# A change to a kernel

A Trainium2 kernel in Tile for eight cores. Each change is traced through the code before it is run; then its result is given, and at the end why.

## The inputs

From the reference program:

~~~python
kernel_name = 'mk_prb_d1_jaxref_r8_d39e0a'
~~~

The reference program's inputs, by name, type and shape, before any split over the cores:

~~~text
L0_attn_x: bfloat16 [4, 1024, 128]
L0_attn_w_qkv: bfloat16 [384, 128]
L0_attn_w_proj: bfloat16 [128, 128]
L0_attn_b_proj: bfloat16 [128]
L0_attn_rpe_q_table: bfloat16 [16, 8, 63]
L0_attn_rpe_k_table: bfloat16 [16, 8, 63]
L0_attn_rpe_v_table: bfloat16 [16, 63, 8]
L0_ffn_gate_w: bfloat16 [64, 128]
L0_ffn_gate_b: bfloat16 [64]
L0_ffn_w1: bfloat16 [64, 88, 128]
L0_ffn_w2: bfloat16 [64, 128, 88]
L0_ffn_w3: bfloat16 [64, 88, 128]
L0_ffn_ws1: bfloat16 [176, 128]
L0_ffn_ws2: bfloat16 [128, 176]
L0_ffn_ws3: bfloat16 [176, 128]
~~~

## The kernel

This version passes the check below. Parts that the changes do not touch are left out, as marked.

~~~python
import numpy as np
import concourse.bass as bass
import concourse.tile as tile
from concourse import mybir
BF = mybir.dt.bfloat16
F32 = mybir.dt.float32
I32 = mybir.dt.int32
U32 = mybir.dt.uint32
ACTF = mybir.ActivationFunctionType
ALU = mybir.AluOpType
AX = mybir.AxisListType
SCALE = 8 ** -0.5
# ... lines 13 to 36 left out
def kernel(tc, ins, outs):
    nc = tc.nc
    V, S, G, T, Y = nc.vector, nc.scalar, nc.gpsimd, nc.tensor, nc.sync
# ... lines 40 to 43 left out
    def mm(o, l, r, start=False):
        T.matmul(o, lhsT=l, rhs=r, start=start, stop=True, skip_group_check=True)
# ... lines 46 to 48 left out
    def flat(t):
        return t[:].rearrange("p a b -> p (a b)")
# ... lines 51 to 58 left out
    ):
        def bank(shape=(128, 512), name="bk"):
            return PM.tile(list(shape), F32, name=name, tag="m")
        xt = C.tile([128, 8, 128], BF, name="xt")
        Y.dma_start(out=xt[:, 0:4], in_=x[bass.ds(pid * 512, 512), :].rearrange("(p t) c -> p t c", t=4))
        S.dma_start(out=xt[:, 4:8], in_=x[bass.ds((pid // 2) * 1024 + (1 - half) * 512, 512), :].rearrange("(p t) c -> p t c", t=4))
        wqkv = C.tile([128, 3, 128], BF, name="wqkv")
        Y.dma_start(out=wqkv[:], in_=ins["L0_attn_w_qkv"][:, :].rearrange("(a p) c -> p a c", p=128))
        rk_in = C.tile([128, 63], BF, name="rk_in")
        S.dma_start(out=rk_in[:], in_=ins["L0_attn_rpe_k_table"][:, :, :].rearrange("h d m -> (h d) m"))
# ... lines 69 to 78 left out
        gb = C.tile([128, 64], BF, name="gb")
# ... lines 80 to 85 left out
        w1_in = C.tile([88, 8, 128], BF, name="w1_in")
        w3_in = C.tile([88, 8, 128], BF, name="w3_in")
        w2_in = C.tile([128, 8, 88], BF, name="w2_in")
        def late_loads():
# ... lines 90 to 97 left out
        def iota(shape, pattern, base, cm, name, dt=F32):
            t_ = C.tile(shape, dt, name=name)
            G.iota(t_[:], pattern, base=base, channel_multiplier=cm, allow_small_or_imprecise_dtypes=True)
            return t_
# ... lines 102 to 110 left out
        def dummies(n):
            pw = bank()
            for _ in range(n):
                mm(pw[:], warm[:, 0:128], warm[:], start=True)
        iopi = iota([128, 1], [[0, 1]], 0, 1, "iopi", I32)
        iop = iota([128, 1], [[0, 1]], 0, 1, "iop")
        iof = iota([128, 128], [[1, 128]], 0, 0, "iof")
        odd_tab = iota([128, 8], [[0, 4], [1, 2]], 0, 0, "odd_tab")
        pid_tab = iota([128, 8], [[1, 8]], 0, 0, "pid_tab")
        rtab = C.tile([128, 5, 32], F32, name="rtab")
        G.memset(rtab[:], 0.0)
        G.memset(rtab[:, 0, 10:13], 1.0)
        G.memset(rtab[:, 1:4:2, 0:8], 1.0)
        G.memset(rtab[:, 1, 10:11], 1.0)
        G.memset(rtab[:, 2, 8:9], 1.0)
        G.memset(rtab[:, 3, 11:12], 1.0)
        G.memset(rtab[:, 4, 9:10], 1.0)
# ... lines 128 to 134 stand in the diff
        zero(tk_p)
        G.memset(vvs[:, 0:4].rearrange("p a b c -> p (a b c)").bitcast(F32), ones2)
        G.memset(vvs[:, 8:11].rearrange("p a b c -> p (a b c)").bitcast(F32), ones2)
        kds = [C.tile([128, 4, 34, 32], BF, name=f"kd{i}") for i in range(2)]
        qds = [C.tile([128, 4, 512], BF, name=f"qd{i}") for i in range(2)]
        zero(kds[0])
        pv = PB.tile([16, 320, 8], BF, name="pv", tag="big", bufs=1)
        G.memset(pv[:].rearrange("h u d -> h (u d)").bitcast(U32), 0)
# ... lines 143 to 149 stand in the diff
                zero(arr[nm], V)
            onesr = C.tile([1, 128], BF, name="onesr")
            V.memset(onesr[:], 1.0)
            ones16 = C.tile([16, 1], BF, name="ones16")
# ... lines 154 to 157 left out
            V.tensor_scalar(natp[:], iop[:], -2.0, 127.0, op0=ALU.mult, op1=ALU.add)
            V.tensor_scalar(odd[:, 1:2], odd[:, 0:1], -1.0, 1.0, op0=ALU.mult, op1=ALU.add)
            is_odd, is_even = odd[:, 0:1], odd[:, 1:2]
            V.scalar_tensor_tensor(natp[:], natp[:], is_odd, iop[:], op0=ALU.mult, op1=ALU.add)
            pint = C.tile([128, 4], I32, name="pint")
            for j, (op_, val) in enumerate(((ALU.bitwise_and, 31), (ALU.arith_shift_right, 3), (ALU.bitwise_and, 7), (ALU.bitwise_and, 63))):
                V.tensor_scalar(pint[:, j:j + 1], iopi[:], val, None, op0=op_)
            perm = C.tile([128, 128], BF, name="perm")
            V.tensor_scalar(perm[:], iof[:], natp[:], None, op0=ALU.is_equal)
            pf = C.tile([128, 4], F32, name="pf")
            V.tensor_copy(pf[:], pint[:])
            r31, pdiv8, pmod8, pmod64 = (pf[:, j:j + 1] for j in range(4))
            ident = C.tile([128, 128], BF, name="ident")
            V.tensor_scalar(ident[:], iof[:], iop[:], None, op0=ALU.is_equal)
# ... lines 172 to 178 stand in the diff
                        fill.pop(0)()
                yi = C.tile([128, n], I32, name=name + "_yi")
                V.tensor_scalar(yi[:], va.bitcast(I32), 1, None, op0=ALU.logical_shift_right)
                other()
# ... lines 183 to 200 stand in the diff
                    V.bn_stats(st[:, t], src[t])
                for t in range(n):
# ... lines 203 to 209 stand in the diff
            def eff1(nm, src):
                blend[nm] = C.tile([128, 63], F32, name=nm + "_t")
                V.tensor_scalar(blend[nm][:], src[:], is_even, None, op0=ALU.mult)
            def eff2(nm, src, dst):
                V.scalar_tensor_tensor(dst[:], src[:, ::-1], is_odd, blend[nm][:], op0=ALU.mult, op1=ALU.add)
            def arow(nm, row, tab, m):
                V.tensor_scalar(arr[nm][:, :, row], hm[:], tab[:, m:m + 1], SCALE, op0=ALU.mult, op1=ALU.mult)
            oh32 = C.tile([128, 32], F32, name="oh32")
            rtmp = C.tile([128, 5, 32], F32, name="rtmp")
            rowi = C.tile([128, 5], F32, name="rowi")
            fill = [
# ... lines 221 to 231 stand in the diff
            for t in (4, 5, 6):
# ... lines 233 to 277 stand in the diff
        q8 = C.tile([128, 512], BF, name="q8", tag="sE")
        tq_d = D.tile([8, 16, 320], BF, name="tq_d")
        tk_d = D.tile([8, 16, 288], BF, name="tk_d")
        mask16 = C.tile([128, 512], BF, name="mask16")
        sel = C.tile([128, 32], BF, name="sel")
        def near_k():
            p_ = bank()
            mm(p_[:], wT[:, 1], xnT[:, 0:512], start=True)
            V.tensor_copy(k8[:, 0:512], p_[:])
            p_ = bank()
            mm(p_[:], wT[:, 1], xnT[:, 512:1024], start=True)
            S.copy(k8[:, 512:1024], p_[:])
            Y.dma_start(out=k8_d[:].rearrange("d h n -> h d n"), in_=k8[:, 0:544])
        def near_q():
# ... lines 292 to 295 left out
        def near_tables():
# ... lines 297 to 308 left out
        def expand(g, masks=True):
            krep = PB.tile([128, 4, 544], BF, name="krep", bufs=1)
            qrep = PB.tile([128, 4, 512], BF, name="qrep", bufs=1)
            tqs[g] = PB.tile([128, 4, 320], BF, name="tqx", bufs=2)
            tks[g] = PB.tile([128, 4, 288], BF, name="tkx", bufs=2)
            for dst, d_, n, step in ((krep, k8_d, 544, 0), (qrep, q8_d, 512, 0), (tks[g], tk_d, 288, 1), (tqs[g], tq_d, 320, 1)):
                a = d_[:]
                m = 4 * n - 16 * step
                src = bass.AP(a.tensor, a.offset + 4 * g * n, [[step, 16], [16 * n, 8], [1, m]])
                Y.dma_start(out=flat(dst)[:, 0:m], in_=src)
            E["krep", g], E["qrep", g] = krep, qrep
        def mask_k(g):
            kd, krep = kds[g % 2], E["krep", g]
            V.tensor_tensor(kd[:, :, :, 0:16], krep[:].rearrange("p h (b l) -> p h b l", l=16), mask16[:, 0:16].unsqueeze(1).unsqueeze(1).to_broadcast([128, 4, 34, 16]), op=ALU.mult)
        def mask_q(g):
            qd, qrep = qds[g % 2], E["qrep", g]
            V.tensor_tensor(qd[:], qrep[:], mask16[:].unsqueeze(1).to_broadcast([128, 4, 512]), op=ALU.mult)
        rvt = C.tile([1, 2, 128], F32, name="rvt")
        rvrow = C.tile([1, 2, 128], BF, name="rvrow")
        def value_rows():
            V.tensor_scalar(rvt[:], rvn[:, ::-1], is_even[:1], None, op0=ALU.mult)
            V.scalar_tensor_tensor(rvrow[:], rvn[:], is_odd[:1], rvt[:], op0=ALU.mult, op1=ALU.add)
        def values(side, J0, n):
            p_ = bank((128, 4, 128))
            for k_ in range(n):
                J = J0 + k_
                mm(p_[:, k_], xnT[:, J * 128:J * 128 + 128], wT[:, 2], start=(k_ == 0))
                mm(p_[:, k_], onesr[:], rvrow[:, side])
            i = VIDX[(side, J0)]
# ... lines 338 to 346 stand in the diff
            G.tensor_tensor(pv[:, 287:317], rv[:, 1:31], rv[:, 0:1].to_broadcast([16, 30, 8]), op=ALU.subtract)
            Y.dma_start(out=pv_d[:], in_=pv[:])
            for i in range(2):
                zero(bts[i])
            zero(kds[1])
        def load_tv(g):
            a = pv_d[:]
            tvs[g] = PB.tile([128, 4, 190, 8], BF, name="tvx", bufs=2)
            src = bass.AP(a.tensor, a.offset + 4 * g * 320 * 8, [[8, 128], [320 * 8, 4], [1, 190 * 8]])
            Y.dma_start(out=tvs[g][:].rearrange("p h u d -> p h (u d)"), in_=src)
        pidf = C.tile([128, 1], F32, name="pidf")
# ... lines 358 to 370 stand in the diff
        def scores(items, ps):
            uns = [units_of_bank(b) for b, h in items]
            for n in range(4):
                for k_, (b, h) in enumerate(items):
                    if n < len(uns[k_]):
                        J, it, nit, col, side = uns[k_][n]
                        g, r = h // 4, 32 * (h % 4)
                        mm(ps[:, k_, col:col + 128 * nit], kA[g][r:r + 32, J * 128:J * 128 + 128], qA[g][r:r + 32, side, it * 128:(it + nit) * 128], start=(n == 0))
        def op(grp, n, o, l, r, start=False):
            return (grp, max(n, 60), lambda: mm(o, l, r, start=start))
        def near_ops(b, h, ps):
# ... lines 382 to 384 left out
            hh = h % 4
            p4 = ps.rearrange("p (j c) -> p j c", c=128)
            qh = qds[(h // 4) % 2][:, hh].rearrange("p (t c l) -> p t c l", c=8, l=16)
            ops = []
# ... lines 389 to 414 left out
        def value_ops(b, h, pr, av, started):
            ops = []
# ... lines 417 to 421 left out
        def table_ops(h, P, te):
            t4 = te[:].rearrange("p (t c) -> p t c", c=128)
            P0, P1, P2 = (p_.rearrange("p (j c) -> p j c", c=128) for p_ in P)
            ops = []
            def part(cb, lo, t0, nt, src, first=False):
                for grp in range(4):
                    l = tvs[h // 4][:, h % 4, lo + 4 * grp:lo + 4 * grp + 4, :].rearrange("p u d -> p (u d)")
                    ops.append(op(grp, 16 * nt, t4[32 * grp:32 * grp + 32, t0:t0 + nt, 16 * cb:16 * cb + 16], l, src[:, 0:nt, 16 * cb:16 * cb + 16], start=first))
            for cb in range(8):
                part(cb, 112 - 16 * cb, 0, 4, P0, cb == 0)
            for cb in (6, 7):
                part(cb, 240 - 16 * cb, 0, 4, P1)
            for cb in (0, 1):
                part(cb, 174 - 16 * cb, 1, 3, P2)
            return ops
        def run_ops(ops):
            queues = [[o for o in ops if o[0] == grp] for grp in range(4)]
            at, t_ = [0] * 4, [0] * 4
            while True:
                live = [grp for grp in range(4) if at[grp] < len(queues[grp])]
                if not live:
                    break
                grp = min(live, key=lambda k_: (t_[k_], k_))
                _, cost, call = queues[grp][at[grp]]
# ... lines 446 to 451 stand in the diff
            a3 = at[:].rearrange("p (n r) -> p n r", r=32)
            rec = W.tile([128, 16], F32, name="rec", bufs=2)
            V.reciprocal(rec[:], a3[:, :, 8])
            bt = bts[g % 2]
            V.tensor_tensor(bt[:, :, 0:8], a3[:, :, 0:8], rec[:].unsqueeze(2).to_broadcast([128, 16, 8]), op=ALU.mult)
            V.transpose(oT[g][:, 0], flat(bt))
# ... lines 458 to 469 stand in the diff
                if pos < len(items):
                    big = SIZES[step % len(SIZES)]
                    chunk = items[pos:pos + big]
                    n = len(chunk)
                    pos += n
                    ps = PS.tile([128, big, 512], F32, name=f"s{big}", tag=f"s{big}", bufs=1)
                    scores(chunk, ps)
                    for k_, (b, h) in enumerate(chunk):
                        ops += near_ops(b, h, ps[:, k_])
                    near_n = len(ops)
# ... lines 480 to 486 stand in the diff
                    fresh = chunk
                for due, h, tm in [e for e in sels if e[0] <= step]:
                    g, r = h // 4, 32 * (h % 4)
                    ops.append(op(h % 4, 512, avs[g][r:r + 32, :], sel[:], tm[:]))
                    tables[g] -= 1
                sels = [e for e in sels if e[0] > step]
                count = 0
                masks = []
                while ready and count < 5:
                    b, h = ready[0]
                    g = h // 4
                    if g not in avs:
                        if any(k_ not in done_groups for k_ in avs):
                            break
                        avs[g] = PAV.tile([128, 512], F32, name="av")
                    ready.pop(0)
                    count += 1
                    left[g] -= 1
                    ops += value_ops(b, h, prob[(b, h)], avs[g], started)
# ... lines 506 to 515 stand in the diff
                    sels.append((step + 2, h, tm))
                for g in groups:
                    if g in avs and g not in done_groups and left[g] == 0 and tables[g] == 0:
                        finish_group(g, avs[g])
                        done_groups.append(g)
                todo.append(fresh)
                if len(todo) >= (2 if step > 3 else 9):
                    while len(todo) > 1:
                        ready += todo.pop(0)
# ... lines 525 to 533 stand in the diff
        cum_d = D.tile([8, 8, 512], BF, name="cum_d")
        def softmax64(pl, n, name):
            mx = C.tile([128, n], F32, name=name + "_mx")
            V.tensor_reduce(mx[:], pl, axis=AX.X, op=ALU.max)
            sc = C.tile([128, n, 64], F32, name=name + "_sc", tag="sI")
            V.tensor_tensor(sc[:], pl, mx[:].unsqueeze(2).to_broadcast([128, n, 64]), op=ALU.subtract)
            S.activation(sc[:], sc[:], ACTF.Exp)
            sm = C.tile([128, n], F32, name=name + "_sm")
            V.tensor_reduce(sm[:], sc[:], axis=AX.X, op=ALU.add)
            V.reciprocal(sm[:], sm[:])
            return sc, sm
        def gate1b():
            p_ = bank()
            mm(p_[:, 0:64], gw_in[:], ident[:64, :64], start=True)
            V.tensor_copy(gwT[:], p_[:, 0:64])
            pg = bank((128, 4, 128))
            for t in range(4):
                mm(pg[:, t], E["xn32", t][:], ident32[:], start=(t == 0))
            V.tensor_copy(gx[:].rearrange("p (q t) -> p q t", t=4), pg[:].rearrange("p t q -> p q t"))
            G.tensor_copy(gxb[:], gx[:])
        def gate2a():
            pl = bank((128, 4, 64))
            for t in range(4):
                mm(pl[:, t], gx[:, t * 128:t * 128 + 128], gwT[:], start=(t == 0))
            sc, sm = softmax64(pl[:], 4, "gate")
# ... lines 559 to 568 stand in the diff
            pc = bank((64, 4, 128))
            for t in range(4):
                mm(pc[:, t], msel[:, t], upper[:], start=(t == 0))
            cum = C.tile([64, 512], BF, name="cum", tag="sE")
            V.tensor_copy(cum[:], flat(pc))
            with tc.collective(replica_groups=GROUPS, shared_outs=[cum_d[:]], sems=1) as cc:
                (recv,) = cc.sems
                cc.remote_dma_broadcast_einops(cum_d[:], cum[:], remote_sem=recv, rearrange="R (S e) f -> S e R f")
                cc.wait_inc(recv, 16, acquire=[cum_d[:]])
        w1T = C.tile([128, 8, 88], BF, name="w1T")
        w3T = C.tile([128, 8, 88], BF, name="w3T")
        s1T = C.tile([128, 2, 88], BF, name="s1T")
        s3T = C.tile([128, 2, 88], BF, name="s3T")
        s2T = C.tile([88, 2, 128], BF, name="s2T")
        def weights_up(src, dst, e0):
# ... lines 584 to 590 stand in the diff
            w2T = E["w2T"]
# ... lines 592 to 635 stand in the diff
            for t in range(4):
                mm(pz[:, t], onesr[:], bp_in[:], start=(t == 0))
                for a in range(2):
                    mm(pz[:, t], hs[a][:, t::4], s2T[:, a])
            V.tensor_tensor(acc[:], pz[:], xt[:, 0:4], op=ALU.add)
        flag = C.tile([1, 1], I32, name="flag")
        m4 = C.tile([16, 5], F32, name="m4")
        def bound(part):
            if part == 0:
                E["hmb"] = C.tile([128, 16], BF, name="hmb")
                V.tensor_copy(E["hmb"][:], hm[:])
                E["sq"] = []
                for j, (src, lo_, n, sc_) in enumerate(((q8, 0, 512, 1.0), (k8, 0, 512, 1.0), (k8, 512, 512, 1.0), (rk, 0, 63, 1.0), (rq, 0, 63, SCALE))):
                    sq = C.tile([128, n], BF, name=f"sq{j}")
                    G.tensor_tensor(sq[:], src[:, lo_:lo_ + n], src[:, lo_:lo_ + n], op=ALU.mult)
                    E["sq"].append(sq)
            if part == 1:
                for j in range(5):
                    p_ = bank()
                    n = 63 if j > 2 else 512
                    mm(p_[:16, 0:n], E["hmb"][:], E["sq"][j][:], start=True)
                    V.tensor_reduce(m4[:, j:j + 1], p_[:16, 0:n], axis=AX.X, op=ALU.max)
            if part == 2:
                b_ = C.tile([16, 4], F32, name="b_")
                V.tensor_tensor(b_[:, 0:1], m4[:, 1:2], m4[:, 2:3], op=ALU.max)
                V.tensor_tensor(b_[:, 1:2], b_[:, 0:1], m4[:, 3:4], op=ALU.add)
                V.tensor_tensor(b_[:, 1:2], b_[:, 1:2], m4[:, 0:1], op=ALU.mult)
                V.scalar_tensor_tensor(b_[:, 0:1], b_[:, 0:1], SCALE * SCALE, m4[:, 4:5], op0=ALU.mult, op1=ALU.mult)
                V.tensor_tensor(b_[:, 0:1], b_[:, 0:1], b_[:, 1:2], op=ALU.add)
                okb = C.tile([16, 1], BF, name="okb")
                V.tensor_scalar(okb[:], b_[:, 0:1], SAFE, None, op0=ALU.is_le)
                p_ = bank()
                mm(p_[:1, 0:1], okb[:], ones16[:], start=True)
                V.tensor_scalar(flag[:], p_[:1, 0:1], -1.0, 16.0, op0=ALU.mult, op1=ALU.add)
# ... lines 670 to 687 left out
        def slots2():
# ... lines 689 to 693 left out
            for k_ in range(4):
                mm(pre[:, k_], esel[:, k_ % 2], cw[:, k_ // 2], start=(k_ == 0))
# ... lines 696 to 698 left out
            V.tensor_reduce(ntile[:], full_t[:], axis=AX.X, op=ALU.add)
            V.tensor_tensor(full_t[:], full_t[:], pre[:], op=ALU.mult)
            rank = C.tile([128, 4], F32, name="rank")
            V.tensor_reduce(rank[:], full_t[:], axis=AX.X, op=ALU.max)
            V.tensor_scalar(rank[:], rank[:], -1.0, pmod64, op0=ALU.mult, op1=ALU.add)
            rowf = C.tile([128, 4], F32, name="rowf")
            V.tensor_scalar(rowf[:], ntile[:], 31.0, None, op0=ALU.min)
# ... lines 706 to 712 stand in the diff
        def slots3():
            ntile, rank, gr = E["ntile"], E["rank"], E["gr"]
            tin_f = C.tile([128, 4], F32, name="tin_f")
            junk = C.tile([128, 128], BF, name="junk")
            for k_ in range(4):
                V.tensor_scalar(junk[:], gr[:, k_], rank[:, k_:k_ + 1], 0.0, op0=ALU.is_le, op1=ALU.add, accum_out=tin_f[:, k_:k_ + 1])
            tok = C.tile([128, 4], F32, name="tok")
            V.scalar_tensor_tensor(tok[:], ntile[:], 128.0, tin_f[:], op0=ALU.mult, op1=ALU.add)
            toku = C.tile([128, 4], U32, name="toku")
# ... lines 722 to 735 stand in the diff
        def expert1b():
            xeT = C.tile([128, 512], BF, name="xeT")
            pe = bank((128, 4, 128))
            for k_ in range(4):
                mm(pe[:, k_], E["xn"][k_][:], ident[:], start=(k_ == 0))
            V.tensor_copy(xeT[:], flat(pe))
            E["xeT"] = xeT
        def expert2():
            xeT, e_of = E["xeT"], E["e_of"]
            gwTb = C.tile([128, 64], BF, name="gwTb")
            V.tensor_copy(gwTb[:], gwT[:])
            pl2 = bank((128, 4, 64))
            for k_ in range(4):
                mm(pl2[:, k_], xeT[:, k_ * 128:k_ * 128 + 128], gwTb[:], start=(k_ == 0))
            sc2, sm2 = softmax64(pl2[:], 4, "eg")
            eg = C.tile([128, 4], F32, name="eg")
            V.scalar_tensor_tensor(eg[:], pidf[:].to_broadcast([128, 4]), 8.0, e_of[:], op0=ALU.mult, op1=ALU.add)
            wsl = C.tile([128, 4], F32, name="wsl")
            for k_ in range(4):
                oh = W.tile([128, 64], F32, name="oh")
                V.scalar_tensor_tensor(oh[:], iof[:, :64], eg[:, k_:k_ + 1], sc2[:, k_], op0=ALU.is_equal, op1=ALU.mult)
# ... lines 757 to 772 stand in the diff
                mm(py[r:r + 64, e // 2], he[:, 64 * e:64 * e + 64], E["w2T"][:, e], start=(e < 2))
            pay = C.tile([128, 4, 132], BF, name="pay")
            zero(pay)
            for k_ in range(4):
                V.tensor_scalar(pay[:, k_, 0:128], py[:, k_], wsl[:, k_:k_ + 1], None, op0=ALU.mult)
            V.tensor_copy(pay[:, :, 128], E["ntile"][:])
            V.tensor_copy(pay[:, :, 129], E["tin_f"][:])
            with tc.collective(replica_groups=GROUPS, shared_outs=[ally[:]], sems=1) as cc:
                (recv,) = cc.sems
                cc.remote_dma_broadcast_einops(ally[:], flat(pay), remote_sem=recv, repeat="R p f -> S p R f")
                cc.wait_inc(recv, 16, acquire=[ally[:]])
        al4 = ally[:].rearrange("p r (k f) -> p (r k) f", f=132)
        def combine1():
            rel = C.tile([128, 32], F32, name="rel")
            V.scalar_tensor_tensor(rel[:], al4[:, :, 128], 128.0, al4[:, :, 129], op0=ALU.mult, op1=ALU.add)
            offs = C.tile([128, 1], F32, name="offs")
            V.tensor_scalar(offs[:], pidf[:], -512.0, -256.0, op0=ALU.mult, op1=ALU.add)
            V.tensor_scalar(rel[:], rel[:], offs[:], None, op0=ALU.add)
            E["rel"] = rel
            E["pm"] = bank()
# ... lines 793 to 799 stand in the diff
            V.tensor_copy(E["yT"][:], E["pm"][:])
        lo = half * 512
        def project_out(po, gs, first):
            for g in gs:
                of = oT[g][:].rearrange("p a n -> p (a n)")
                for t in range(4):
                    mm(po[:, t], of[:, bass.ds(lo + t, 128, step=4)], wpP[:, g], start=(first and g == gs[0] and t == 0))
        def early_out():
            E["base"] = base = C.tile([128, 4, 128], F32, name="base", tag="sD")
            po = bank((128, 4, 128))
            for t in range(4):
                mm(po[:, t], E["yT"][:, t::4], ident[:], start=(t == 0))
# ... lines 812 to 837 stand in the diff
            26: [weights_out2, lambda: weights_up(w3_in, w3T, 4)],
            27: [expert1a, lambda: expand(3)],
            28: [lambda: weights_down(0)],
# ... lines 841 to 850 stand in the diff
            44: [lambda: combine2(12)],
            45: [lambda: combine2(16)],
            46: [lambda: combine2(20)],
# ... lines 854 to 858 left out
        with tc.manual_schedule(engines=ORDERED):
            attend([0, 1, 2, 3], orders, hooks)
        po = bank((128, 4, 128))
        project_out(po, (3,), True)
        fin = C.tile([128, 512], BF, name="fin")
        V.tensor_tensor(fin[:], flat(E["base"]), flat(po), op=ALU.add)
        every = PB.tile([128, 8, 512], BF, name="every", tag="big", bufs=1)
        with tc.collective(replica_groups=GROUPS, shared_outs=[every[:]], sems=1) as cc:
            (recv,) = cc.sems
            cc.remote_dma_broadcast_einops(every[:], fin[:], remote_sem=recv, repeat="R p f -> S p R f")
            cc.wait_inc(recv, 16, acquire=[every[:]])
        o_ap = out[:, :, :]
        dst = bass.AP(o_ap.tensor, 0, [[512, 128], [65536, 8], [1, 512]])
        Y.dma_start(out=dst, in_=every[:])
~~~

## The check

Each version is built for the chip and then run in the instruction-level simulator with its race detector on. The run must end, and the outputs must be finite and agree with the reference within bounds. A version can fail by a data race, a semaphore race, a deadlock, NaN or inf, wrong values, a read of memory that it has not written, or a refusal by the build. The simulator fills memory that was never written with NaN and refuses most reads of bytes that still belong to an earlier tile. Tile gives a tile its slot at its first write; tiles of one tag take their slots in the order in which the code first writes them, while other ready work may be reordered; a deadlock over slots is found when the kernel is built.

## Change 1, to the kernel above

~~~diff
--- before.py
+++ after.py
@@ -128,7 +128,8 @@
         vvs = C.tile([128, 11, 16, 32], BF, name="vv")
         ones2 = float(np.array([0x3F803F80], np.uint32).view(np.float32)[0])
         G.memset(vvs[:, 4:8].rearrange("p a b c -> p (a b c)").bitcast(F32), ones2)
-        io16 = iota([128, 512], [[0, 32], [1, 16]], 0, 0, "io16", BF)
+        io16 = C.tile([128, 512], BF, name="io16", tag="sN")
+        G.iota(io16[:], [[0, 32], [1, 16]], base=0, channel_multiplier=0, allow_small_or_imprecise_dtypes=True)
         tq_p = C.tile([128, 320], BF, name="tq_p")
         tk_p = C.tile([128, 288], BF, name="tk_p")
         zero(tq_p)
@@ -143,7 +144,7 @@
         bts = [C.tile([128, 16, 32], BF, name=f"bt{i}") for i in range(2)]
         kA, qA, tqs, tks, tvs, E = {}, {}, {}, {}, {}, {}
         arr, wA = {}, {}
-        ORDERED = {mybir.EngineType.PE, mybir.EngineType.DVE, mybir.EngineType.Activation, mybir.EngineType.SP}
+        ORDERED = {mybir.EngineType.PE, mybir.EngineType.DVE, mybir.EngineType.Activation, mybir.EngineType.SP, mybir.EngineType.Pool}
         with tc.manual_schedule(engines=ORDERED):
             for nm in ("k", "q"):
                 arr[nm] = C.tile([128, 16, 32], BF, name="arr_" + nm, tag={"k": "sG", "q": "sH"}[nm])
@@ -172,7 +173,7 @@
             hm = C.tile([128, 16], F32, name="hm")
             V.tensor_scalar(hm[:], iof[:, :16], pdiv8, None, op0=ALU.is_equal)
             V.tensor_scalar(arr["k"][:, :, 0:8], iof[:].rearrange("p (h d) -> p h d", d=8), iop[:], None, op0=ALU.is_equal)
-            def rsqrt(va, n, name, fill=()):
+            def rsqrt(va, n, name, fill=(), steps=3):
                 fill = list(fill)
                 def other():
                     if fill:
@@ -183,18 +184,22 @@
                 y = C.tile([128, n], F32, name=name + "_y")
                 V.tensor_scalar(y[:].bitcast(I32), yi[:], -1, 0x5F3759DF, op0=ALU.mult, op1=ALU.add)
                 other()
-                t_ = C.tile([128, n], F32, name=name + "_t")
-                for _ in range(3):
-                    V.scalar_tensor_tensor(t_[:], y[:], -0.5, y[:], op0=ALU.mult, op1=ALU.mult)
-                    other()
-                    V.tensor_tensor(t_[:], t_[:], va, op=ALU.mult)
-                    other()
-                    V.scalar_tensor_tensor(y[:], t_[:], 1.5, y[:], op0=ALU.add, op1=ALU.mult)
-                    other()
+                for k_ in range(steps):
+                    y = newton(y, va, n, f"{name}{k_}", other)
                 while fill:
                     other()
                 return y
-            def norm(src, n, name, fill=()):
+            def newton(y, va, n, name, other=lambda: None):
+                t_ = C.tile([128, n], F32, name=name + "_t")
+                V.scalar_tensor_tensor(t_[:], y[:], -0.5, y[:], op0=ALU.mult, op1=ALU.mult)
+                other()
+                V.tensor_tensor(t_[:], t_[:], va, op=ALU.mult)
+                other()
+                y2 = C.tile([128, n], F32, name=name + "_y")
+                V.scalar_tensor_tensor(y2[:], t_[:], 1.5, y[:], op0=ALU.add, op1=ALU.mult)
+                other()
+                return y2
+            def norm(src, n, name, fill=(), steps=3):
                 st = C.tile([128, n, 6], F32, name=name + "_st")
                 mv = C.tile([128, n, 2], F32, name=name + "_mv")
                 for t in range(n):
@@ -203,7 +208,7 @@
                     V.bn_aggr(mv[:, t], st[:, t])
                 va = C.tile([128, n], F32, name=name + "_va")
                 V.tensor_scalar(va[:], mv[:, :, 1], EPS, None, op0=ALU.add)
-                return mv, rsqrt(va[:], n, name, fill)
+                return mv, va, rsqrt(va[:], n, name, fill, steps)
             rk = C.tile([128, 63], F32, name="rk")
             rq = C.tile([128, 63], F32, name="rq")
             blend = {}
@@ -221,11 +226,19 @@
                 lambda: V.tensor_scalar(arr["q"][:, :, 0:8], iof[:].rearrange("p (h d) -> p h d", d=8), iop[:], SCALE, op0=ALU.is_equal, op1=ALU.mult),
                 lambda: eff1("rq", rq_in), lambda: eff1("rk", rk_in), lambda: eff2("rq", rq_in, rq), lambda: eff2("rk", rk_in, rk),
                 lambda: arow("k", 8, rq, 0), lambda: arow("k", 9, rq, 62), lambda: arow("q", 10, rk, 62), lambda: arow("q", 11, rk, 0),
-                lambda: V.tensor_scalar(oh32[:], iof[:, :32], r31, None, op0=ALU.is_equal),
-                lambda: V.tensor_tensor(rtmp[:], rtab[:], oh32[:].unsqueeze(1).to_broadcast([128, 5, 32]), op=ALU.mult),
             ]
-            dummies(16)
-            mv, rs = norm([xt[:, t] for t in range(8)], 8, "ln", fill)
+            V.tensor_scalar(oh32[:], iof[:, :32], r31, None, op0=ALU.is_equal)
+            V.tensor_tensor(rtmp[:], rtab[:], oh32[:].unsqueeze(1).to_broadcast([128, 5, 32]), op=ALU.mult)
+            V.tensor_reduce(rowi[:], rtmp[:], axis=AX.X, op=ALU.add)
+            kon, qm0, qc0, qm1, qc1 = (rowi[:, j:j + 1] for j in range(5))
+            dummies(9)
+            wT = C.tile([128, 3, 128], BF, name="wT")
+            pT = bank((128, 4, 128))
+            for i in range(3):
+                mm(pT[:, i], wqkv[:, i], ident[:], start=(i == 0))
+            S.copy(wT[:], pT[:, 0:3])
+            dummies(12)
+            mv, va, rs = norm([xt[:, t] for t in range(8)], 8, "ln", fill, 2)
             nmr = C.tile([128, 8], F32, name="nmr")
             V.scalar_tensor_tensor(nmr[:], mv[:, :, 0], -1.0, rs[:], op0=ALU.mult, op1=ALU.mult)
             xnb = C.tile([128, 1024], BF, name="xnb", tag="sA")
@@ -233,45 +246,46 @@
                 S.activation(xnb[:, t * 128:t * 128 + 128], xt[:, t], ACTF.Identity, scale=rs[:, t:t + 1], bias=nmr[:, t:t + 1])
             for t in (7, 0, 1, 2, 3):
                 V.tensor_scalar(xnb[:, t * 128:t * 128 + 128], xt[:, t], mv[:, t, 0:1], rs[:, t:t + 1], op0=ALU.subtract, op1=ALU.mult)
-            V.tensor_reduce(rowi[:], rtmp[:], axis=AX.X, op=ALU.add)
-            kon, qm0, qc0, qm1, qc1 = (rowi[:, j:j + 1] for j in range(5))
-            dummies(8)
-            pA = {}
-            for nm, i in (("k", 1), ("q", 0)):
-                wA[nm] = C.tile([128, 512], BF, name="wA_" + nm)
-                pA[nm] = bank()
-                mm(pA[nm][:], wqkv[:, i], flat(arr[nm]), start=True)
-                S.copy(wA[nm][:, 0:128], pA[nm][:, 0:128])
-                V.tensor_copy(wA[nm][:, 128:512], pA[nm][:, 128:512])
+            pA = bank((128, 2, 128))
+            for j, (nm, i) in enumerate((("k", 1), ("q", 0))):
+                mm(pA[:, j], wqkv[:, i], flat(arr[nm])[:, 0:128], start=(j == 0))
+            wA0 = C.tile([128, 2, 128], BF, name="wA0")
+            S.copy(wA0[:], pA[:])
+            def wslice(nm, g):
+                return wA0[:, {"k": 0, "q": 1}[nm]] if g == 0 else wA[nm][:, g * 128 - 128:g * 128]
+            def weights_qk(nm):
+                i = {"k": 1, "q": 0}[nm]
+                wA[nm] = C.tile([128, 384], BF, name="wA_" + nm)
+                p_ = bank()
+                mm(p_[:, 0:384], wqkv[:, i], flat(arr[nm])[:, 128:512], start=True)
+                V.tensor_copy(wA[nm][:], p_[:, 0:384])
             xnT = C.tile([128, 1024], BF, name="xnT")
+            px = PS.tile([128, 2, 512], F32, name="px", tag="s2", bufs=1)
+            dummies(2)
             for hf in (1, 0):
-                pt_ = bank((128, 4, 128))
+                pt_ = px[:, hf].rearrange("p (t q) -> p t q", t=4)
                 for t in range(4):
                     slot = (half * (3 - 2 * t) + (t + 4 * hf)) * 128
                     mm(pt_[:, t], xnb[:, bass.ds(slot, 128)], perm[:], start=(t == 0))
-                (S.copy if hf else V.tensor_copy)(xnT[:, hf * 512:hf * 512 + 512].rearrange("p (q t) -> p q t", t=4), pt_[:].rearrange("p t q -> p q t"))
-            def project(g, *halves):
-                if halves[0]:
+                (S.copy if hf else V.tensor_copy)(xnT[:, hf * 512:hf * 512 + 512].rearrange("p (q t) -> p q t", t=4), pt_.rearrange("p t q -> p q t"))
+            def project(g, hf):
+                if hf:
                     kA[g] = PB.tile([128, 1024], BF, name="kA", bufs=2)
                     qA[g] = PB.tile([128, 2, 512], BF, name="qA", bufs=2)
-                for hf in halves:
+                p_ = bank()
+                mm(p_[:], wslice("k", g), xnT[:, hf * 512:hf * 512 + 512], start=True)
+                S.activation(kA[g][:, hf * 512:hf * 512 + 512], p_[:], ACTF.Identity, bias=kon)
+                if hf:
                     p_ = bank()
-                    mm(p_[:], wA["k"][:, g * 128:g * 128 + 128], xnT[:, hf * 512:hf * 512 + 512], start=True)
-                    S.activation(kA[g][:, hf * 512:hf * 512 + 512], p_[:], ACTF.Identity, bias=kon)
-                    if hf:
-                        p_ = bank()
-                        mm(p_[:], wA["q"][:, g * 128:g * 128 + 128], xnT[:, 0:512], start=True)
-                        V.tensor_scalar(qA[g][:, 0], p_[:], qm0, qc0, op0=ALU.mult, op1=ALU.add)
-                        V.tensor_scalar(qA[g][:, 1, 128:512], p_[:, 128:512], qm1, qc1, op0=ALU.mult, op1=ALU.add)
+                    mm(p_[:], wslice("q", g), xnT[:, 0:512], start=True)
+                    V.tensor_scalar(qA[g][:, 0], p_[:], qm0, qc0, op0=ALU.mult, op1=ALU.add)
+                    V.tensor_scalar(qA[g][:, 1, 128:512], p_[:, 128:512], qm1, qc1, op0=ALU.mult, op1=ALU.add)
+            dummies(2)
+            project(0, 1)
+            rs = newton(rs, va[:], 8, "ln2")
             for t in range(4):
                 E["xn32", t] = C.tile([128, 128], F32, name=f"xn32_{t}", tag=f"sx{t}")
                 G.tensor_scalar(E["xn32", t][:], xt[:, t], mv[:, t, 0:1], rs[:, t:t + 1], op0=ALU.subtract, op1=ALU.mult)
-            project(0, 1, 0)
-            wT = C.tile([128, 3, 128], BF, name="wT")
-            pT = bank((128, 4, 128))
-            for i in range(3):
-                mm(pT[:, i], wqkv[:, i], ident[:], start=(i == 0))
-            S.copy(wT[:], pT[:, 0:3])
         k8_d = D.tile([8, 16, 544], BF, name="k8_d")
         q8_d = D.tile([8, 16, 512], BF, name="q8_d")
         k8 = C.tile([128, 1024], BF, name="k8", tag="sD")
@@ -338,9 +352,9 @@
             V.tensor_copy(vvs[:, i:i + n, :, 0:8], p_[:, 0:n].rearrange("p n (h d) -> p n h d", d=8))
         pv_d = D.tile([16, 320, 8], BF, name="pv_d")
         def value_tables():
-            rv_t = C.tile([16, 63, 8], F32, name="rv_t")
+            rv_t = C.tile([16, 63, 8], F32, name="rv_t", tag="sL")
             V.tensor_scalar(rv_t[:], rv_in[:], is_even[:16], None, op0=ALU.mult)
-            rv = C.tile([16, 63, 8], F32, name="rv")
+            rv = C.tile([16, 63, 8], F32, name="rv", tag="sM")
             V.scalar_tensor_tensor(rv[:], rv_in[:, ::-1, :], is_odd[:16], rv_t[:], op0=ALU.mult, op1=ALU.add)
             G.tensor_tensor(pv[:, 97:158], rv[:, 1:62], rv[:, 62:63].to_broadcast([16, 61, 8]), op=ALU.subtract)
             G.tensor_tensor(pv[:, 0:97], rv[:, 0:1].to_broadcast([16, 97, 8]), rv[:, 62:63].to_broadcast([16, 97, 8]), op=ALU.subtract)
@@ -358,13 +372,13 @@
         ident32 = C.tile([128, 128], F32, name="ident32")
         upper = C.tile([128, 128], BF, name="upper")
         asel = C.tile([128, 4, 128], BF, name="asel")
-        iob = C.tile([128, 512], BF, name="iob")
         def late_constants():
             V.tensor_copy(pidf[:], pid_tab[:, bass.ds(pid, 1)])
             V.tensor_scalar(ident32[:], iof[:], iop[:], None, op0=ALU.is_equal)
             V.tensor_scalar(upper[:], iof[:], iop[:], None, op0=ALU.is_ge)
             zero(asel)
             V.tensor_scalar(asel[:].rearrange("p g (h r) -> p (g h) r", r=32)[:, :, 0:8], iof[:].rearrange("p (h d) -> p h d", d=8), iop[:], None, op0=ALU.is_equal)
+            E["iob"] = iob = C.tile([128, 512], BF, name="iob", tag="sN")
             G.iota(iob[:], [[1, 512]], base=-256, channel_multiplier=0, allow_small_or_imprecise_dtypes=True)
         wpP = C.tile([128, 4, 128], BF, name="wpP")
         oT = [C.tile([128, 2, 512], BF, name=f"oT{g}") for g in range(4)]
@@ -446,6 +460,7 @@
                 call()
                 at[grp] += 1
                 t_[grp] += cost
+            return max(t_)
         def finish_group(g, av):
             at = W.tile([128, 512], F32, name="at", bufs=1)
             V.transpose(at[:], av[:])
@@ -458,12 +473,12 @@
             V.tensor_copy(oT[g][:, 1], oT[g][:, 0, ::-1])
         SIZES = [3, 2]
         def attend(groups, orders, hooks):
-            items = [(orders[g][hh][k_], 4 * g + hh) for g in groups for k_ in range(8) for hh in range(4)]
+            items = [(b, 4 * g + hh) for g in groups for b, hh in orders[g]]
             left = {g: 32 for g in groups}
             tables = {g: 4 for g in groups}
             pos, step = 0, 0
             prob, avs, near, started = {}, {}, {}, set()
-            ready, todo, sels, done_groups = [], [], [], []
+            ready, todo, sels, done_groups, sums = [], [], [], [], []
             while len(done_groups) < len(groups):
                 ops = []
                 fresh = []
@@ -480,7 +495,7 @@
                     if near_n:
                         run_ops(ops)
                         ops = []
-                    pr = PB.tile([128, 3, 512], BF, name="pr", bufs=8)
+                    pr = PB.tile([128, 3, 512], BF, name="pr", bufs=9)
                     S.activation(pr[:, 0:n], ps[:, 0:n], ACTF.Exp)
                     for k_, it in enumerate(chunk):
                         prob[it] = pr[:, k_]
@@ -506,10 +521,15 @@
                     if b < 3:
                         near[(b, h)] = prob[(b, h)]
                         if all((bb, h) in near for bb in range(3)):
-                            te = bank(name="te")
-                            ops += table_ops(h, [near[(bb, h)] for bb in range(3)], te)
-                            masks.append((h, te))
-                run_ops(ops)
+                            sums.append(h)
+                for h in sums[:2]:
+                    te = bank(name="te")
+                    ops += table_ops(h, [near[(bb, h)] for bb in range(3)], te)
+                    masks.append((h, te))
+                sums = sums[2:]
+                spent = run_ops(ops)
+                if step < 8:
+                    dummies(2)
                 for h, te in masks:
                     tm = W.tile([128, 512], BF, name="tm", bufs=3)
                     V.tensor_tensor(tm[:], te[:], mask16[:], op=ALU.mult)
@@ -525,9 +545,11 @@
                 for f in hooks.get(step, ()):
                     f()
                 step += 1
-        FAR = [5, 6, 7, 4, 3, 0, 1, 2]
+        FAR = [(b, hh) for b in (5, 6, 7, 4, 3) for hh in range(4)]
+        FAR += [(0, 0), (0, 1), (1, 0), (0, 2), (1, 1), (2, 0), (0, 3), (1, 2), (2, 1), (1, 3), (2, 2), (2, 3)]
         STAG = [[0, 1, 2, 5, 6, 7, 3, 4], [5, 0, 1, 2, 6, 7, 3, 4], [5, 6, 7, 0, 1, 2, 3, 4], [5, 6, 7, 3, 0, 1, 2, 4]]
-        orders = [[FAR] * 4, STAG, STAG, STAG]
+        MIX = [(STAG[hh][k_], hh) for k_ in range(8) for hh in range(4)]
+        orders = [FAR, MIX, MIX, MIX]
         gx = C.tile([128, 512], F32, name="gx", tag="sF")
         gxb = C.tile([128, 512], BF, name="gxb", tag="sK")
         gwT = C.tile([128, 64], F32, name="gwT")
@@ -559,10 +581,11 @@
             mt = C.tile([128, 4, 64], F32, name="mt")
             top = C.tile([128, 4, 8], F32, name="top")
             msel = C.tile([128, 4, 64], BF, name="msel")
+            V.tensor_tensor(mt[:], sc[:], sm[:].unsqueeze(2).to_broadcast([128, 4, 64]), op=ALU.mult)
+            V.tensor_tensor(mt[:], mt[:], gb[:].unsqueeze(1).to_broadcast([128, 4, 64]), op=ALU.add)
             for t in range(4):
-                V.scalar_tensor_tensor(mt[:, t], sc[:, t], sm[:, t:t + 1], gb[:], op0=ALU.mult, op1=ALU.add)
                 V.max(top[:, t], mt[:, t])
-                V.tensor_scalar(msel[:, t], mt[:, t], top[:, t, 5:6], None, op0=ALU.is_ge)
+            V.tensor_tensor(msel[:], mt[:], top[:, :, 5:6].to_broadcast([128, 4, 64]), op=ALU.is_ge)
             E["msel"] = msel
         def gate2b():
             msel = E["msel"]
@@ -584,7 +607,7 @@
             p_ = bank((128, 4, 88))
             for e in range(4):
                 mm(p_[:, e], src[:, e0 + e], ident[:88, :88], start=(e == 0))
-            V.tensor_copy(dst[:, e0:e0 + 4], p_[:])
+            S.copy(dst[:, e0:e0 + 4], p_[:])
         def weights_down(e0):
             if e0 == 0:
                 E["w2T"] = C.tile([88, 8, 128], BF, name="w2T", tag="sA")
@@ -592,44 +615,43 @@
             p_ = bank((88, 4, 128))
             for e in range(4):
                 mm(p_[:, e], w2_in[:, e0 + e], ident[:], start=(e == 0))
-            V.tensor_copy(w2T[:, e0:e0 + 4], p_[:])
+            S.copy(w2T[:, e0:e0 + 4], p_[:])
         def weights_shared():
             p_ = bank((128, 4, 88))
             for a in range(2):
                 mm(p_[:, a], ws1_in[:, a], ident[:88, :88], start=(a == 0))
                 mm(p_[:, 2 + a], ws3_in[:, a], ident[:88, :88])
-            V.tensor_copy(s1T[:], p_[:, 0:2])
-            V.tensor_copy(s3T[:], p_[:, 2:4])
+            S.copy(s1T[:], p_[:, 0:2])
+            S.copy(s3T[:], p_[:, 2:4])
             p_ = bank((88, 4, 128))
             for a in range(2):
                 mm(p_[:, a], ws2_in[:, a * 88:a * 88 + 88], ident[:], start=(a == 0))
-            V.tensor_copy(s2T[:], p_[:, 0:2])
+            S.copy(s2T[:], p_[:, 0:2])
         def weights_out():
             wpT = C.tile([128, 128], BF, name="wpT")
             p_ = bank((128, 4, 128))
             mm(p_[:, 0], wp_in[:], ident[:], start=True)
-            V.tensor_copy(wpT[:], p_[:, 0])
+            S.copy(wpT[:], p_[:, 0])
             E["wpT"] = wpT
         def weights_out2():
             wpT = E["wpT"]
             p_ = bank((128, 4, 128))
             for g in range(4):
                 mm(p_[:, g], asel[:, g], wpT[:], start=(g == 0))
-            V.tensor_copy(wpP[:], p_[:])
-        def swiglu(p1, p3, name, tag=None):
-            th = W.tile([88, 512], F32, name="th", bufs=1)
-            S.activation(th[:], p1, ACTF.Tanh, scale=0.5)
-            V.scalar_tensor_tensor(th[:], th[:], 1.0, p1, op0=ALU.add, op1=ALU.mult)
-            h_ = C.tile([88, 512], BF, name=name, tag=tag or name)
-            V.scalar_tensor_tensor(h_[:], th[:], 0.5, p3, op0=ALU.mult, op1=ALU.mult)
-            return h_
+            S.copy(wpP[:], p_[:])
+        def swiglu(pp, dst):
+            th = W.tile([88, 256], F32, name="th", bufs=2)
+            S.activation(th[:], pp[:, 0], ACTF.Tanh, scale=0.5)
+            V.scalar_tensor_tensor(th[:], th[:], 1.0, pp[:, 0], op0=ALU.add, op1=ALU.mult)
+            V.scalar_tensor_tensor(dst, th[:], 0.5, pp[:, 1], op0=ALU.mult, op1=ALU.mult)
         hs = {}
-        def shared_up(a):
-            p1 = bank((88, 512))
-            mm(p1[:], s1T[:, a], gxb[:], start=True)
-            p3 = bank((88, 512))
-            mm(p3[:], s3T[:, a], gxb[:], start=True)
-            hs[a] = swiglu(p1[:], p3[:], f"hs{a}", ("sG", "sH")[a])
+        def shared_up(a, c):
+            if c == 0:
+                hs[a] = C.tile([88, 512], BF, name=f"hs{a}", tag=("sG", "sH")[a])
+            pp = bank((88, 2, 256))
+            mm(pp[:, 0], s1T[:, a], gxb[:, c * 256:c * 256 + 256], start=True)
+            mm(pp[:, 1], s3T[:, a], gxb[:, c * 256:c * 256 + 256])
+            swiglu(pp, hs[a][:, c * 256:c * 256 + 256])
         def shared_down():
             E["acc"] = acc = C.tile([128, 4, 128], F32, name="acc", tag="sF")
             pz = bank((128, 4, 128))
@@ -706,7 +728,7 @@
             V.scalar_tensor_tensor(rowf[:], e_of[:], 32.0, rowf[:], op0=ALU.mult, op1=ALU.add)
             rowu = C.tile([128, 4], U32, name="rowu")
             V.tensor_copy(rowu[:], rowf[:])
-            gr = C.tile([128, 4, 128], BF, name="gr")
+            gr = C.tile([128, 4, 128], BF, name="gr", tag="sM")
             for k_ in range(4):
                 G.indirect_dma_start(out=gr[:, k_], out_offset=None, in_=crows, in_offset=bass.IndirectOffsetOnAxis(ap=rowu[:, k_:k_ + 1], axis=0))
             E.update(ntile=ntile, rank=rank, gr=gr)
@@ -722,14 +744,14 @@
             tokc = C.tile([128, 4], F32, name="tokc")
             V.tensor_scalar(tokc[:], tok[:], 4095.0, None, op0=ALU.min)
             V.tensor_copy(toku[:], tokc[:])
-            xe = C.tile([128, 4, 128], BF, name="xe")
+            xe = C.tile([128, 4, 128], BF, name="xe", tag="sL")
             for k_ in range(4):
                 G.indirect_dma_start(out=xe[:, k_], out_offset=None, in_=x, in_offset=bass.IndirectOffsetOnAxis(ap=toku[:, k_:k_ + 1], axis=0))
             E.update(tin_f=tin_f, xe=xe)
         E["ally"] = ally = PB.tile([128, 8, 528], BF, name="ally", tag="big", bufs=1)
         def expert1a():
             xe = E["xe"]
-            emv, ers = norm([xe[:, k_] for k_ in range(4)], 4, "eln")
+            emv, _, ers = norm([xe[:, k_] for k_ in range(4)], 4, "eln")
             E["xn"] = [C.tile([128, 128], BF, name=f"xne{k_}", tag=f"sx{k_}") for k_ in range(4)]
             for k_ in range(4):
                 V.tensor_scalar(E["xn"][k_][:], xe[:, k_], emv[:, k_, 0:1], ers[:, k_:k_ + 1], op0=ALU.subtract, op1=ALU.mult)
@@ -757,16 +779,18 @@
                 V.tensor_reduce(wsl[:, k_:k_ + 1], oh[:], axis=AX.X, op=ALU.add)
             V.tensor_tensor(wsl[:], wsl[:], sm2[:], op=ALU.mult)
             E["wsl"] = wsl
-        def expert3():
+        def expert3(c):
             xeT = E["xeT"]
-            p1 = bank((88, 512))
-            p3 = bank((88, 512))
-            for p_, w_ in ((p1, w1T), (p3, w3T)):
-                for e in range(8):
-                    mm(p_[:, 64 * e:64 * e + 64], w_[:, e], xeT[:, 64 * e:64 * e + 64], start=(e == 0))
-            E["he"] = swiglu(p1[:], p3[:], "he", "sC")
+            if c == 0:
+                E["he"] = C.tile([88, 512], BF, name="he", tag="sC")
+            pp = bank((88, 2, 256))
+            for j, w_ in enumerate((w1T, w3T)):
+                for e in range(4):
+                    n = 4 * c + e
+                    mm(pp[:, j, 64 * e:64 * e + 64], w_[:, n], xeT[:, 64 * n:64 * n + 64], start=(j == 0 and e == 0))
+            swiglu(pp, E["he"][:, c * 256:c * 256 + 256])
         def expert4():
-            he, wsl = E["he"], E["wsl"]
+            he, wsl = E["he"][:], E["wsl"]
             py = bank((128, 4, 128))
             for e in range(8):
                 r = 64 * (e % 2)
@@ -793,7 +817,7 @@
         def combine2(s0):
             for s_ in range(s0, s0 + 4):
                 ohs = W.tile([128, 512], BF, name="ohs", bufs=4)
-                V.tensor_scalar(ohs[:], iob[:], E["rel"][:, s_:s_ + 1], None, op0=ALU.is_equal)
+                V.tensor_scalar(ohs[:], E["iob"][:], E["rel"][:, s_:s_ + 1], None, op0=ALU.is_equal)
                 mm(E["pm"][:], al4[:, s_, 0:128], ohs[:], start=(s_ == 0))
         def combine3():
             E["yT"] = C.tile([128, 512], BF, name="yT", tag="sK")
@@ -812,26 +836,28 @@
             project_out(po, (0, 1, 2), False)
             V.tensor_tensor(base[:], E["acc"][:], po[:], op=ALU.add)
         hooks = {
-            0: [near_k, value_rows],
-            1: [near_q, near_tables, lambda: expand(0)],
-            2: [lambda: values(0, 4, 4), value_tables],
+            0: [near_k, near_q, lambda: project(0, 0), near_tables],
+            1: [value_rows, lambda: expand(0), lambda: values(0, 4, 4)],
+            2: [value_tables],
             3: [lambda: values(0, 0, 4), lambda: load_tv(0), late_constants],
             4: [lambda: values(1, 0, 3), gate1b],
-            5: [late_loads], 8: [lambda: expand(1)],
+            5: [late_loads],
             6: [gate2a],
             7: [lambda: mask_k(0), lambda: mask_q(0)],
+            8: [lambda: weights_qk("k"), lambda: expand(1)],
             9: [gate2b],
-            10: [lambda: project(1, 1), lambda: load_tv(1)],
-            11: [lambda: project(1, 0), lambda: mask_k(1), lambda: mask_q(1)], 12: [weights_shared],
-            13: [lambda: shared_up(0)],
+            10: [lambda: weights_qk("q"), lambda: load_tv(1)],
+            11: [lambda: project(1, 1), lambda: project(1, 0), lambda: mask_k(1), lambda: mask_q(1)],
+            13: [weights_shared],
             14: [slots1],
-            15: [lambda: shared_up(1)],
+            15: [lambda: shared_up(0, 0)],
             16: [slots2, lambda: expand(2)],
-            17: [shared_down, lambda: bound(0)],
-            18: [lambda: load_tv(2), lambda: bound(1)],
+            17: [lambda: shared_up(0, 1), lambda: bound(0)],
+            18: [lambda: load_tv(2), lambda: bound(1), lambda: shared_up(1, 0)],
+            19: [lambda: shared_up(1, 1)],
             20: [lambda: project(2, 1), lambda: bound(2)],
             21: [slots3, lambda: project(2, 0)],
-            22: [lambda: mask_k(2), lambda: weights_up(w1_in, w1T, 0)],
+            22: [lambda: mask_k(2), lambda: shared_down(), lambda: weights_up(w1_in, w1T, 0)],
             23: [lambda: mask_q(2), lambda: weights_up(w1_in, w1T, 4)],
             24: [weights_out],
             25: [lambda: weights_up(w3_in, w3T, 0)],
@@ -841,10 +867,10 @@
             29: [expert1b, lambda: load_tv(3)],
             30: [lambda: weights_down(4)],
             31: [expert2],
-            32: [expert3],
-            33: [lambda: project(3, 1), lambda: mask_k(3)],
+            32: [lambda: expert3(0)],
+            33: [lambda: project(3, 1), lambda: mask_k(3), lambda: expert3(1)],
             34: [lambda: project(3, 0), lambda: mask_q(3)],
-            35: [expert4],
+            36: [expert4],
             41: [combine1, lambda: combine2(0)],
             42: [lambda: combine2(4)],
             43: [lambda: combine2(8)],
~~~

### Trace

1. The diff in order:
   - io16 takes tag sN, and iob moves into late_constants with tag sN.
   - Pool joins `ORDERED`.
   - rsqrt is split into newton, with `steps`; norm also returns va.
   - The row table and wT come earlier, and dummies counts change.
   - wA0 [128,2,128] replaces the first wA slice, and weights_qk makes the other 384 columns.
   - px takes PS tag s2; project handles one half per call.
   - rv_t/xe share sL, and rv/gr share sM.
   - FAR and MIX become (b, hh) lists; pr goes to 9 bufs; `sums` admits two te a step; dummies(2) runs while step < 8.
   - gate2a's loop is merged; PSUM copies go to ScalarE.
   - swiglu, shared_up and expert3 work in 256 columns; hooks move.

2. newton. Can names collide? ln uses ln0, ln1 and later ln2; eln uses eln0 to eln2. All are distinct. `rs` and `va` are tiles, and `va[:]` is passed as an AP. y2 is new at each step, so the xnb readers keep the two-step tile while xn32 reads the three-step one. Two Newton steps leave an error of a few 1e-6, far below bf16.

3. Row table, wT, wA0. rtmp reads rtab (Pool memsets) and oh32 (r31 from pf), all written above. wT reads wqkv and ident, both earlier. pA: j=0 starts the bank, and j=1 finds clear bits and overwrites, which is the zero-region rule of the Trainium skill's PSUM page. `flat(arr[nm])[:, 0:128]` is read after norm has drained `fill`. Slices: g=1 gives 0:128, g=3 gives 256:384, within 384.

4. px. Two banks, shape [128,2,512], the same as s2 in attend. hf=1 fills bank 1 and hf=0 fills bank 0, each with its own start at t=0. Step 1's s2 tile follows the two xnT copies. PE's fill of bank 0 and ScalarE's copy of bank 1 share no bank.

5. project. kA[0] half 0 is now written in hook 0, after step 0's scores on b=5. Which J does b=5 use? units_of_bank is left out, so this stays open and carries no weight. For g=1: weights_qk at 8 and 10, project at 11, first score (item 32) at step 12. arr is read at 8 and 10, before hs takes sG at 15 and sH at 18.

6. attend lists. Chunks are 3, 2, 3, 2; step 12 holds items 30 to 32. Chunk s is usable at step s+2 once step 4 has passed. In FAR the heads complete at items 25, 28, 30, 31, that is at steps 12, 13, 14, 14. Can tm (3 bufs) jam? tm0 is due at 14, and its matmul is queued before step 14's masks; then tm1, tm2, tm3 occupy three slots. Group 1 completes at items 40, 45, 54, 59, one per step. This fits. In steps below 8 no te exists, so dummies(2) competes with none.

7. pr with 9 bufs. Step 9 needs chunk 0, popped at step 5. Step 17 needs chunk 8 (items 20 to 22), whose last use is h2's neighbour h1's table at step 13. Step 21 needs chunk 12, whose item 32 serves h4's table at step 18. All are released earlier in queue order.

8. Correction to step 7: items 20 to 22 are (0,0), (0,1), (1,0), so the last table is simply h1's at step 13. The conclusion stands.

9. swiglu and expert3. pp is [88,2,256] F32, exactly 2 KiB. Only the first matmul starts; the rest write other columns onto clear bits. Each VectorE instruction has one PSUM tensor input (pp) beside th in SBUF. he is complete after hooks 32 and 33, and expert4 runs at 36. hs[1] is complete at 19, and shared_down runs at 22.

10. sL and sM: rv_t and rv are used at step 2, gr comes at 16 and xe at 21. sN: iob's iota at step 3 needs every io16 reader to be earlier; near_tables is left out but now runs at step 0. No printed io16 reader comes later.

11. Pool in `ORDERED`. Until now Pool work could move ahead of its code position. Which slot hand-over needs that? Tag sE: `q8 = C.tile([128, 512], BF, name="q8", tag="sE")` and `cum = C.tile([64, 512], BF, name="cum", tag="sE")`. cum's first write is `V.tensor_copy(cum[:], flat(pc))` in gate2b, hook 9. q8's last reader is in bound(0), hook 17: `G.tensor_tensor(sq[:], src[:, lo_:lo_ + n], ...)` with src = q8 for j=0. cum therefore cannot get the slot until the hook-17 Pool multiply has run.

12. Does that close in the old code? The multiply depends only on q8 and a fresh sq0, so an unordered Pool could issue it any time after near_q, before cum. The old hooks also have gate2b at 9 and bound(0) at 17, so the passing version relied on exactly this freedom.

13. With Pool ordered, what precedes the multiply on Pool? slots2 in hook 16 issues `G.indirect_dma_start(out=gr[:, k_], ... ap=rowu[:, k_:k_ + 1])`. rowu comes from `V.tensor_copy(rowu[:], rowf[:])`, a VectorE instruction of hook 16. VectorE is ordered too, and its cum copy of hook 9 stands before that.

14. The cycle: VectorE's cum copy waits for q8's release; the release waits for Pool's sq0; sq0 sits behind the gr gather; the gather waits for rowu; rowu sits behind the cum copy. No timing breaks it. It assumes one slot for sE. C's pool line is left out, but printed C tiles never pass bufs, tags such as sE exist to reuse space, and a single slot fits the hand-overs seen.

15. Remaining places. gate2a's merged ops read sc, sm, gb in SBUF with matching [128,4,64] shapes, and `top[:, :, 5:6]` broadcasts over 64. The S.copy evacuations write bf16 to SBUF, which is legal. expert1a unpacks three values, matching norm. `E["iob"]` is set at step 3 and read from 41.

16. Forecast: the arithmetic, shapes and bank flags look sound. The open unit order in step 5 is only possible trouble, while the sE cycle holds on every schedule and would be met when slots are assigned. A deadlock at build is expected, subject to C having one buffer per tag.

Verdict before the run: it deadlocks (chance of passing: 10 in 100).

### Result

The version deadlocked.

~~~text
concourse.bass_interp.DeadlockException: Deadlock detected!
Tile cum_904 (needed by I-905, InstTensorCopy from kernel.py::596) is waiting for a slot of tag 'sE' of pool 'const' (bufs=1); all of that tag's slots are held by q8_358.
Tile krep_1664 (needed by I-1668, InstDMACopy from kernel.py::332) is waiting for a slot of tag 'krep' (without tag= or offset=, a tile's tag is its name) of pool 'probs' (bufs=1); all of that tag's slots are held by krep_792.
Tile bk_1089 (needed by I-1090, InstMatmult from kernel.py::45) is waiting for a slot of tag 'm' of pool 'ps_m' (bufs=2); all of that tag's slots are held by bk_1033, bk_899.
If the tiles on a line above must be live at the same time, raise bufs= for their tag or give some of them another tag.
Core 0, ins I-909, InstRemoteDMABroadcastHostgenTriggerAnt from kernel.py::599 deadlocked waiting for instruction I-905, InstTensorCopy from kernel.py::596 to complete in instruction I-909
Core 0, ins I-910, InstRemoteWaitInc from kernel.py::600 deadlocked waiting for instruction I-909, InstRemoteDMABroadcastHostgenTriggerAnt from kernel.py::599 to complete in instruction I-910
Core 0, ins I-1035, InstTensorCopy from kernel.py::261 deadlocked waiting for instruction I-905, InstTensorCopy from kernel.py::596 to start in instruction I-1035
Core 0, ins I-1091, InstActivation from kernel.py::277 deadlocked waiting for instruction I-1090, InstMatmult from kernel.py::45 to complete in instruction I-1091
Core 0, ins I-1093, InstMatmult from kernel.py::45 deadlocked waiting for instruction I-1035, InstTensorCopy from kernel.py::261 to complete in instruction I-1093
Core 0, ins I-1093, InstMatmult from kernel.py::45 deadlocked waiting for instruction I-1090, InstMatmult from kernel.py::45 to start in instruction I-1093
Core 0, ins I-1094, InstTensorScalarPtr from kernel.py::281 deadlocked waiting for instruction I-1093, InstMatmult from kernel.py::45 to complete in instruction I-1094
[cut]
~~~

## Trying a fix

Steps 11 to 14 of the trace found this fault: `cum_904`, needed by I-905, waits for the one `sE` slot held by `q8_358`, and I-909 waits for I-905. The `krep` and `m` lines follow from the stalled engines. `bound(0)` must come before `gate2b` in Pool order.

~~~diff
--- before.py
+++ after.py
@@ -846,5 +846,5 @@
             7: [lambda: mask_k(0), lambda: mask_q(0)],
             8: [lambda: weights_qk("k"), lambda: expand(1)],
-            9: [gate2b],
+            9: [lambda: bound(0), gate2b],
             10: [lambda: weights_qk("q"), lambda: load_tv(1)],
             11: [lambda: project(1, 1), lambda: project(1, 0), lambda: mask_k(1), lambda: mask_q(1)],
@@ -853,5 +853,5 @@
             15: [lambda: shared_up(0, 0)],
             16: [slots2, lambda: expand(2)],
-            17: [lambda: shared_up(0, 1), lambda: bound(0)],
+            17: [lambda: shared_up(0, 1)],
             18: [lambda: load_tv(2), lambda: bound(1), lambda: shared_up(1, 0)],
             19: [lambda: shared_up(1, 1)],
~~~

The `sq` multiplies need only values ready long before step 9, so on the ordered Pool they release `q8` before `cum` and its broadcast. Pool stays ordered and no tile is added, so the SBUF total is unchanged. Pool reached I-909, so its earlier work is clear. A second wait cycle in `slots1`, a race, or the unit order left open in step 5 may still show; the printed later hand-overs look forward only. Chance of passing: 69 in 100.

The patched version passed the check.

The pass confirms that moving `bound(0)` before `gate2b` lets `q8` go, and no second cycle showed; the patched version was not run on a chip. The fault is cured and Pool stays ordered; given up is the later place of the squares. "Pool reached I-909, so its earlier work is clear" was an inference: the message names no engine for I-909. That later hand-overs were sound rested partly on left-out lines such as `slots1`.

## Why change 1 failed

A tile's first write into a one-buffer tag waits for the last use of the tile that holds the slot. An engine in `ORDERED` keeps code order, so that use must not stand behind work that needs the new tile. The rule comes from the tags and the check's slot rules. Before the change Pool was unordered, and the multiply could issue as soon as its inputs were ready.

On a chip. The build stops while the instructions are being ordered, so no program exists and nothing reaches a chip.

The trace in hindsight. Steps 11 to 14 decided it and hold. Step 14 took one slot for C, whose pool line is left out; `bufs=1` in the message settles that. The printed part of the message does not name the Pool multiply that keeps `q8_358` alive; that link comes from the code, and the patch, which moves only `bound(0)`, bears it out.

Step 13 did not raise the broadcast of `gate2b` itself as a possible earlier blocker on Pool. Moving `bound(0)` in front of `gate2b` covers that path as well as the one through `rowu`.

The counts of step 6 come out right when recounted: chunks of 3 and 2 put items 30 to 32 in step 12, FAR's heads complete at items 25, 28, 30 and 31, and those of group 1 at 40, 45, 54 and 59.

Step 5's unit order and step 10's `near_tables` rested on left-out lines. The patched version keeps both, and the check accepts them. The trace named no second fault, and the run showed none.

To carry over. When an engine is added to a manual schedule's ordered set, check each tag whose old tile that engine reads or writes, the single-slot tags first: that use must come in code order before any work on the engine that depends on the first write of the tile that takes its slot.
